# A change to a kernel

A Trainium2 kernel in raw Bass. Each change is traced through the code before it is run; then its result is given, and at the end why.

## The inputs

From the reference program:

~~~python
kernel_name = 'mk_flamingo_gated_d2_seqx_r8_112fb4'
~~~

The reference program's inputs, by name, type and shape:

~~~text
x: float32 [64, 64, 128]
ctx_1024: float32 [64, 64, 128]
g_xattn: float32 [2]
g_ffn: float32 [2]
L0_xattn_wq: float32 [128, 128]
L0_xattn_wk: float32 [128, 128]
L0_xattn_wv: float32 [128, 128]
L0_xattn_wo_w: float32 [128, 128]
L0_xattn_wo_b: float32 [128]
L0_ffn_gate_w: float32 [64, 128]
L0_ffn_gate_bias: float32 [64]
L0_ffn_Wg: float32 [64, 88, 128]
L0_ffn_Wu: float32 [64, 88, 128]
L0_ffn_Wd: float32 [64, 128, 88]
L0_ffn_Sg: float32 [176, 128]
L0_ffn_Su: float32 [176, 128]
L0_ffn_Sd: float32 [128, 176]
L1_xattn_W_q: float32 [128, 128]
L1_xattn_b_q: float32 [128]
L1_xattn_W_k: float32 [128, 128]
L1_xattn_b_k: float32 [128]
L1_xattn_W_v: float32 [128, 128]
L1_xattn_b_v: float32 [128]
L1_xattn_W_o: float32 [128, 128]
L1_xattn_b_o: float32 [128]
L1_ffn_Wg: float32 [128, 8]
L1_ffn_W1: float32 [8, 128, 512]
L1_ffn_b1: float32 [8, 512]
L1_ffn_W2: float32 [8, 512, 128]
L1_ffn_b2: float32 [8, 128]
~~~

## The kernel

This version passes the check below. Parts that the changes do not touch are left out, as marked.

~~~python
import numpy as np
from contextlib import ExitStack
import concourse.bass as bass
from concourse import mybir
ALU = mybir.AluOpType
ACT = mybir.ActivationFunctionType
AX = mybir.AxisListType
F32 = mybir.dt.float32
F32R = mybir.dt.float32r
BF16 = mybir.dt.bfloat16
I32 = mybir.dt.int32
U32 = mybir.dt.uint32
P = 128
BATCH, SEQ, D = 64, 64, 128
TOK = BATCH * SEQ
# ... lines 16 to 19 left out
GTOK = GB * SEQ
GROUPS = TOK // GTOK
LAGS = 6
STEPS = GROUPS + LAGS - 1
FULL = GROUPS + 2
STRIPS = 4
VW = HD + 1
E0, I0, TOPG0 = 64, 88, 4
RSCALE = 2.5
WROW = 2 * I0 + P
TILES = TOK // P
TOPK0 = 8
HALVES = 2
HGROUPS = GROUPS // HALVES
HTILES = TILES // HALVES
CAP = TOK // HALVES + P
BLOCKS = TOK // HALVES * TOPK0 // P + E0
DUMMIES = E0
# ... lines 38 to 40 left out
NB = 4
SHB = TILES // 2
HRTB = BLOCKS // NB
RTB = HALVES * HRTB
NBT = SHB + RTB
XR = 3
YR = 2
# ... lines 48 to 55 left out
LATER = 5
FIRST_SHIFT = 8
EARLY = 5
E1, F1 = 8, 512
SHARED = 176
ROUTED0 = E0 * I0
CHUNKS = ((ROUTED0 + SHARED) // P + 1, E1 * F1 // P)
CW = (3 * P, 2 * P)
# ... lines 64 to 70 stand in the diff
BATCHES1 = BLOCKS1 // NB
RT1 = HALVES * BATCHES1
NBLOCKS1 = HALVES * BLOCKS1
WRING = 4
FTILES = 4
LATE_Y = (1, 6)
# ... lines 77 to 83 stand in the diff
    c[:, C_ID:C_JM] = np.eye(P)
    c[:, C_JM:C_HM] = (row // 64)[:, None] == np.arange(2)
    c[:, C_HM:C_COS] = ((row % 32) // HD)[:, None] == np.arange(4)
    half = D // 2
# ... lines 88 to 98 left out
def spread_rows():
    row = np.arange(P)
# ... lines 101 to 104 left out
    for h in range(HALVES):
        b[0, B_BASE + h * E0:B_BASE + (h + 1) * E0] = e * (CAP - P)
        b[1, B_BASE + h * E0:B_BASE + (h + 1) * E0] = e * P
        b[2, B_BASE + h * E0:B_BASE + (h + 1) * E0] = h * E0 * (CAP - P)
        b[3, B_BASE + h * E0:B_BASE + (h + 1) * E0] = h * (HROWS - E0 * (CAP - P))
        b[:, B_AT + h * BLOCKS:B_AT + (h + 1) * BLOCKS] = np.arange(BLOCKS) + h * HROWS // P
        b[:, B_OFF + h * E0:B_OFF + (h + 1) * E0] = (e * CAP + h * HROWS) * D
        b[:, B_SHIFT + h * E0:B_SHIFT + (h + 1) * E0] = h * BLOCKS * P - (e * CAP + h * HROWS)
    b[:, B_ROW:B_AT] = np.arange(BLOCKS)
    k = np.zeros((P, K_END), np.float32)
    e = np.arange(E1)
    for h in range(HALVES):
        mine = slice(h * E1, (h + 1) * E1)
        k[0, K_BASE:K_AT][mine] = e * (CAP - P)
        k[1, K_BASE:K_AT][mine] = e * P
        k[2, K_BASE:K_AT][mine] = h * E1 * (CAP - P)
# ... lines 121 to 129 stand in the diff
    out_dram = out.rearrange("b s d -> (b s) d").rearrange("(t p) d -> p t d", p=P)
    with ExitStack() as ctx:
        def sb(name, shape, dt=F32):
            return ctx.enter_context(nc.sbuf_tensor(name, shape, dt))
        def sem(name):
            return ctx.enter_context(nc.semaphore(name))
        bank = [ctx.enter_context(nc.psum_tensor(f"bank{i}", [P, 512], F32)) for i in range(8)]
        score = bank[0:4]
        w0, w1, w2, w3 = bank[4:8]
# ... lines 139 to 150 stand in the diff
        band = sb("band", [P, 64], BF16)
        blk = sb("blk", [P, B_END])
        lei = sb("lei", [P, P], BF16)
        ones = sb("ones", [P, P], BF16)
# ... lines 155 to 161 stand in the diff
        wxflat = wx[:].rearrange("p e w -> p (e w)")
# ... lines 163 to 178 stand in the diff
        top8p = sb("top8p", [P, TILES, TOPK0])
        slot = sb("slot", [P, TILES, TOPK0], U32)
        wk = sb("wk", [P, TILES, TOPK0])
        gscale = sb("gscale", [P, 1])
# ... lines 183 to 185 left out
        tabT = sb("tails", [1, HALVES * E0], I32)
        nblkP = sb("nblkP", [E0, HALVES, P])
        shift_row = sb("shift_row", [P, HALVES, E0])
        blk1 = sb("blk1", [P, K_END])
        base1 = sb("base1", [P, HALVES, E1], BF16)
        total1 = sb("total1", [P, HALVES, E1], BF16)
        masks1 = sb("masks1", [P, 4, 3, E1], BF16)
# ... lines 193 to 202 stand in the diff
        tabW1, tabR1 = (tabs1[:, 2 * E1 + i * NBLOCKS1:2 * E1 + (i + 1) * NBLOCKS1] for i in range(2))
        top8y = sb("top8y", [P, HTILES, TOPK0])
        row_f = sb("row_f", [P, P])
        row_part = sb("row_part", [P, 3, P], BF16)
# ... lines 207 to 265 left out
        s_const, s_spread, s_ffw, s_out = sem("const_loaded"), sem("spread_loaded"), sem("mixture_loaded"), sem("out_stored")
        s_wexp, s_pad = sem("experts_loaded"), sem("pads_zeroed")
        s_tail, s_scat = [[sem(f"{n}{h}") for h in range(HALVES)] for n in ("tails_zeroed", "rows_scattered")]
        s_load = [sem(f"rows_loaded{i}") for i in range(XR)]
        s_store = [sem(f"rows_stored{i}") for i in range(YR)]
        s_gath = [sem(f"rows_gathered{i}") for i in range(4)]
# ... lines 272 to 278 left out
            return late_more[:, r - 4], s_more[r - 4], (n + 1) * TOPK0 * 16
        def rounds(r):
            return sum((i + 4) % LATE_RING == r for i in range(HTILES))
        b_xt, b_xtc, b_gu, b_act, b_h = sem("blk_xt"), sem("blk_xt_copied"), sem("blk_gate_up"), sem("blk_act"), sem("blk_hid")
# ... lines 283 to 289 stand in the diff
        l_xt, l_xtc, l_wc, l_up, l_act = sem("late_xt"), sem("late_xt_copied"), sem("late_w_copied"), sem("late_up"), sem("late_act")
        s_once, s_row = sem("gates_then_bias_row"), sem("bias_split")
        s_ctx, s_first = [sem(f"ctx_loaded{i}") for i in range(2)], sem("projections_loaded")
        l_y, l_yc, l_comb = sem("late_down"), sem("late_y_copied"), sem("late_combined")
        s_setup, s_half = sem("identities_made"), sem("half_made")
# ... lines 295 to 315 left out
        def registers(eng, table, at, n, top):
            _, values = nc.values_load_multi_w_load_instructions(
                table[:, at:at + n], engines=(eng.engine,), min_val=0, max_val=top,
                skip_runtime_bounds_check_because="the table holds clamped block numbers")
            return values
# ... lines 321 to 326 stand in the diff
                pre = f"L{L}_"
                for n, s in ((1, "k"), (0, "q")):
                    src = A[pre + "w" + s]
                    sp.dma_start(wqk[:, n, 0:src.shape[1]], src).then_inc(S["weights"], 16)
                sp.dma_start(wv[:], A[pre + "wv"]).then_inc(S["weights"], 16)
            def small(L, S):
                pre = f"L{L}_"
                if L == 0:
                    sp.dma_start(gates[:, 0:2], A["g_xattn"].rearrange("(a n) -> a n", a=1).to_broadcast([P, 2])).then_inc(S["others"], 16)
                    sp.dma_start(gates[:, 2:4], A["g_ffn"].rearrange("(a n) -> a n", a=1).to_broadcast([P, 2])).then_inc(S["others"], 16)
# ... lines 337 to 346 left out
            def load_x(part):
                t, end = PARTS[part]
                sp.dma_start(x[:, t * P:end * P].rearrange("p (t d) -> p t d", d=P), x_dram[:, t:end, :]).then_inc(s_x[part], 16)
            mixed = A["mix0"].rearrange("p (c w) -> p c w", w=CW[0])
            def load_piece(e, c, times, q, r, n):
# ... lines 352 to 354 left out
                sp.dma_start(wexp[q:q + n, experts, 2 * I0:WROW], mixed[r:r + n, chunks, 2 * P:3 * P]).then_inc(s_wexp, 16)
# ... lines 356 to 360 left out
            def load_mixture():
                mixed1 = A["mix1"].rearrange("p (e c a n) -> p e c a n", e=E1, c=FC, a=2)
                for e in range(E1):
# ... lines 364 to 388 stand in the diff
                    sp.wait_ge(b_xt, SHB + m - XR + 1)
# ... lines 390 to 395 stand in the diff
            sp.dma_start(blk[:], A["sel0"]).then_inc(s_spread, 16)
            sp.dma_start(blk1[:], A["sel1"]).then_inc(s_spread, 16)
            load_x(1)
            small(0, layers[0])
            for part in range(2, len(PARTS)):
                load_x(part)
            load_experts()
            sp.wait_ge(s_setup, 7)
# ... lines 404 to 410 stand in the diff
            for h in range(HALVES):
                sp.wait_ge(s_tab, h + 1)
                for e in range(0, E0, 4):
                    zero_tails(h * E0 + e, 4)
            sp.wait_ge(s_pad, HALVES * (DUMMIES + E1) * 16)
            sp.wait_ge(s_tail[0], E0 * 16)
            sp.wait_ge(s_scat[0], HTILES * TOPK0 * 16)
            sp.wait_ge(s_tab, 4)
            for m in range(RTB):
                if m == HRTB:
                    sp.wait_ge(s_tail[1], E0 * 16)
                    sp.wait_ge(s_scat[1], HTILES * TOPK0 * 16)
                load_rows(m)
                if m == HRTB // 2:
                    sp.wait_ge(s_slot, GROUPS * 2)
# ... lines 426 to 428 left out
            for h in range(HALVES):
                zero_late_tails(h)
                sp.wait_ge(l_tab, (3, 6)[h])
                sp.wait_ge(s_tail[h], (E0 + E1) * 16)
# ... lines 433 to 448 stand in the diff
            def attention(L):
                S = layers[L]
                pe.wait_ge(s_setup, 5)
                pe.wait_ge(S["weights"], (L + 1) * N_FIRST)
                if L:
                    pe.wait_ge(S["others"], N_OTHERS)
                    pe.matmul(w2[:, 384:512], bcol[:, 2:3].to_broadcast([P, P]), wo[:], start=True, stop=True).then_inc(s_once, 1)
                    pe.wait_ge(S["prep"], 1)
                mask, totals, bases = ((masks, total, base), (masks1, total1, base1))[L]
                masked, summed, ranked, keyed = ((s_mask, s_cum, s_rank, s_key), (l_mask, l_cum, l_rank, l_slot))[L]
                def step(j, f, m, v, b, r, k, piece=""):
                    F, M, V, B, R, K = j, j - 1, j - 2, j - 3, j - 4, j - 5
                    EL = (E0, E1)[L]
                    def scores():
# ... lines 463 to 466 left out
                        for half in range(2):
                            for side in range(2):
                                for u in range(4):
                                    rows = slice(32 * u, 32 * u + 32)
# ... lines 471 to 494 left out
                    def values(u):
# ... lines 496 to 500 left out
                        for pair in range(4):
                            h = u * 4 + pair % 2 * 2
                            at = pair // 2 * 8 * VW + (u % 2 * 4 + pair % 2 * 2) * VW
                            for b2 in range(2):
                                mm = pe.matmul(w2[b2 * SEQ:(b2 + 1) * SEQ, at:at + 2 * VW],
                                               work2[:, u % 2, pair * P + b2 * SEQ:pair * P + (b2 + 1) * SEQ],
                                               vm[:, V % 3, pair // 2 * 2 + b2, h:h + 2, :], start=True, stop=True,
                                               skip_group_check=True)
# ... lines 509 to 568 left out
                    def rank_rows():
# ... lines 570 to 579 left out
                        own, before = mask[:, K % 4, 0:2, :], mask[:, K % 4, 2, :].unsqueeze(1).to_broadcast([P, 2, EL])
# ... lines 581 to 614 left out
                return step
            def late_tables(h, part, w):
                if part == 0:
# ... lines 618 to 627 stand in the diff
                if part == 0:
                    pe.wait_ge(s_cum, GROUPS)
                    pe.wait_ge(s_key, GROUPS)
# ... lines 631 to 646 left out
            def experts():
                pe.wait_ge(s_wexp, N_EXP)
                ident = cst[:, C_ID:C_ID + P]
                offsets = {}
# ... lines 651 to 713 left out
            def late_experts(step):
                S = layers[1]
                pe.wait_ge(s_ffw, N_MIX)
                pe.wait_ge(l_tab, 3)
                pe.wait_ge(S["probs"], GROUPS * 4)
                pe.wait_ge(S["pt_copied"], GROUPS * 4)
                pe.wait_ge(S["o_done"], GROUPS * 2)
                ident = cst[:, C_ID:C_ID + P]
                offsets = {}
                def turn_rows(m):
                    pe.wait_ge(s_load[m % XR], (RTB // XR + m // XR + 1) * NB * 16)
# ... lines 725 to 731 stand in the diff
                    if i % NB == 0:
                        pe.wait_ge(l_xtc, m + 1)
                        offsets[m] = registers(pe, tabW1, m * NB, NB, (E1 - 1) * W1ROW)
# ... lines 735 to 775 left out
        def _(act):
            def attention(L):
# ... lines 778 to 788 left out
                def step(j, f, m, v, b, r, k, piece=""):
                    F, M, V, B, R, K = j, j - 1, j - 2, j - 3, j - 4, j - 5
# ... lines 791 to 892 left out
            def experts():
# ... lines 894 to 910 left out
                def store_rows(m):
                    act.wait_ge(b_yc, SHB + m + 1)
                    act.dma_start(ys[m * NB * P:(m + 1) * NB * P, :].rearrange("(b p) d -> p b d", p=P), yb[:, m % YR, :, :].bitcast(I32)).then_inc(s_store[m % YR], 16)
# ... lines 914 to 922 left out
            def late_experts(step):
                def copy_rows(m):
# ... lines 925 to 927 left out
                    act.activation(xgT1[:, m % 2, :, :].rearrange("p b n -> p (b n)"), bank[0][:, :], ACT.Copy).then_inc(l_xtc, 1)
                def gelus(i):
                    act.wait_ge(l_up, i + 1)
                    if i >= WRING:
                        act.wait_ge(l_y, i - WRING + 1)
                    for c in range(FC):
# ... lines 934 to 942 stand in the diff
                    m = i // NB
                    if i == 0: step(FULL, *has_group(FULL), "attn"); step(FULL, *has_group(FULL), "turn")
                    if i == 1: step(FULL, *has_group(FULL), "logits")
                    if i == 3: step(FULL, *has_group(FULL), "exp")
                    if i == 5: step(FULL, *has_group(FULL), "norm")
                    if i == 7: step(FULL + 1, *has_group(FULL + 1), "turn")
# ... lines 949 to 956 stand in the diff
        @block.vector
        def _(dve):
            dve.wait_ge(s_const, 16)
            dve.tensor_copy(idr[:], cst[:, C_ID:C_ID + P]).then_inc(s_setup, 1)
            dve.tensor_copy(idb[:], cst[:, C_ID:C_ID + P]).then_inc(s_setup, 1)
            dve.tensor_copy(band[:], cst[:, C_BAND:C_BAND + 64]).then_inc(s_setup, 1)
            dve.memset(ones[:], 1.0)
# ... lines 964 to 973 stand in the diff
                            cst[:, C_JM:C_JM + 2].unsqueeze(1).to_broadcast([P, 3 * GB * HEADS // 2, 2]))
            def attention(L):
                S = layers[L]
                E = (E0, E1)[L]
                def split_row():
                    at = L * 9
                    for i in range(3):
                        dve.wait_ge(s_row, at + 2 * i + 1)
# ... lines 982 to 1012 left out
                def step(j, f, m, v, b, r, k, piece=""):
                    F, M, V, B, R, K = j, j - 1, j - 2, j - 3, j - 4, j - 5
# ... lines 1015 to 1088 left out
                    def ranks(n):
                        done = R * (5, 4)[L] + (1 - L)
# ... lines 1091 to 1140 left out
                    def choose(n):
# ... lines 1142 to 1145 left out
                            dve.wait_ge(S["chain"], R * 6 + n)
                        if n == 0:
                            dve.wait_ge(S["route"], R * 4 + 4)
# ... lines 1149 to 1157 stand in the diff
                                                  ALU.mult)
                        elif n == 2:
                            a = dve.tensor_reduce(weights, parts, AX.X, ALU.add)
                        elif n == 3:
# ... lines 1162 to 1178 left out
                    def slot_late_rows(n):
                        spots = picked[:, 2:4, :, :]
                        if n == 0:
# ... lines 1182 to 1188 stand in the diff
                            dve.tensor_tensor(spots, chosen[:, K * 2:K * 2 + 2, :, :],
                                              w1[:, 384:384 + 2 * E1].rearrange("p (t e) -> p t e", e=E1).unsqueeze(2).to_broadcast([P, 2, TOPK1, E1]),
                                              ALU.mult).then_inc(l_place, 1)
                            if HGROUPS <= K < HGROUPS + 3:
                                late_tables(0, K - HGROUPS, w1)
                        else:
                            dve.wait_ge(l_place, K + 1)
                            dve.tensor_reduce(place1[:, K * 2:K * 2 + 2, :], spots, AX.X, ALU.add).then_inc(l_slot, 1)
                            dve.wait_ge(l_slot, K * 2 + 1)
                            dve.tensor_copy(slot1[:, K * 2:K * 2 + 2, :], place1[:, K * 2:K * 2 + 2, :]).then_inc(l_slot, 1)
                    def key_rows():
                        dve.wait_ge(s_rank, K + 1)
                        if K % HGROUPS == HGROUPS - 1:
                            tails = slice(K // HGROUPS * E0, (K // HGROUPS + 1) * E0)
# ... lines 1203 to 1281 left out
                    part_neg(0)
                    part_stats(1)
                    constants_spread()
                    part_neg(1)
# ... lines 1286 to 1292 stand in the diff
                    dve.wait_ge(l_nb, at + 1)
                    dve.tensor_scalar(n[1], n[0], ROUND, None, ALU.add).then_inc(l_nb, 1)
# ... lines 1295 to 1310 stand in the diff
                if part == 0:
                    dve.tensor_scalar(nblk[0:E0, 0, :], w2[0:E0, 0:HALVES], P / 2 - 0.5, 1.0 / P, ALU.add, ALU.mult).then_inc(s_nb, 1)
                    dve.wait_ge(s_nb, 1)
# ... lines 1314 to 1317 left out
                    for h in range(HALVES):
                        dve.tensor_copy(nblkP[:, h, :], nblk[0:E0, 2, h:h + 1].to_broadcast([E0, P])).then_inc(s_nb, 1)
# ... lines 1320 to 1330 left out
            def experts():
# ... lines 1332 to 1344 left out
                def add_shared(n):
                    dve.wait_ge(b_y, n + 1)
                    xt = x[:, n * 2 * P:(n + 1) * 2 * P]
                    dve.scalar_tensor_tensor(xt, bank[7][:, 0:2 * P], gates[:, 2:3], xt, ALU.mult, ALU.add).then_inc(b_yc, 1)
                def shift_keys(h, part):
                    tiles = slice(h * HTILES, (h + 1) * HTILES)
                    mine, moved = key[:, tiles, :], work2[:].rearrange("p a n -> p (a n)").rearrange("p (t e) -> p t e", e=E0)
                    at = 1 + h * 4
# ... lines 1353 to 1435 left out
            def combine(t):
                for part in range(PIECES):
                    combine_part(t, part)
            def combine_part(t, part):
                rows, ready, count = gathered(t)
# ... lines 1441 to 1443 left out
                xt = x[:, t * P:(t + 1) * P]
# ... lines 1445 to 1448 left out
            def late_experts(step):
                offsets = {}
                def copy_weights(i):
                    m, b = i // NB, i % NB
                    if i % BLOCKS1 == 0:
                        dve.wait_ge(l_tab, (3, 6)[i // BLOCKS1])
                    if i == 0:
                        dve.wait_ge(s_ffw, N_MIX)
                    if b == 0:
                        offsets[m] = registers(dve, tabW1, m * NB, NB, (E1 - 1) * W1ROW)
                    if i >= WRING:
                        dve.wait_ge(l_act, i - WRING + 1)
                    dve.tensor_copy(wcopy[:, i % WRING, :], wxflat[:, bass.ds(offsets[m][b], W1C)]).then_inc(l_wc, 1)
# ... lines 1462 to 1496 stand in the diff
                    if i in (16, 20, 24):
                        dve.wait_ge(l_sum, i // 4 - 3)
                        late_tables(1, i // 4 - 4, bank[7])
# ... lines 1500 to 1504 left out
                    if i == 6: step(FULL, *has_group(FULL), "weights")
                    if i == 9: step(FULL + 1, *has_group(FULL + 1), "logits")
                    if i == 10: step(FULL + 1, *has_group(FULL + 1), "slots")
# ... lines 1508 to 1518 stand in the diff
            attention(0)
            experts()
            late_experts(attention(1))
        @block.gpsimd
        def _(pool):
# ... lines 1524 to 1529 left out
            def gather(i):
# ... lines 1531 to 1540 left out
                if k == 0 and t - h * HTILES >= ring:
                    pool.wait_ge(s_comb, (t - ring + 1) * TOPK0)
                elif k == 0 and t - HTILES >= LATE_RING - 4:
                    pool.wait_ge(s_comb, (t - LATE_RING + 1) * TOPK0)
                rows, ready, _ = gathered(t)
                pool.indirect_dma_start(rows[:, k, :].bitcast(I32), None, ys,
                                        bass.IndirectOffsetOnAxis(ap=slot[:, t, k:k + 1], axis=0)).then_inc(ready, 16)
            def scatter_late(i):
                t, k = i // TOPK1, i % TOPK1
# ... lines 1550 to 1569 stand in the diff
                pool.wait_ge(S[done], unit * 2 + 1)
                pool.tensor_tensor(inverse, plus, mhalf[:, 0:plus.shape[1]], ALU.pow).then_inc(S[done], 1)
            def deviation2(S, g):
# ... lines 1573 to 1578 left out
            sent = 0
# ... lines 1580 to 1583 left out
            for j in range(3, GROUPS + 3):
                sent = scatter_some(EARLY, max(j - LAGS + 1, 0))
                deviation2(layers[0], j - 3)
                sent = scatter_some(EARLY, max(j - LAGS + 1, 0))
# ... lines 1588 to 1598 left out
            sent = 0
            def fetch_or_send(j, n):
                if fetched < TILES * TOPK0:
                    end = min(fetched + n, TILES * TOPK0)
                    for i in range(fetched, end):
                        gather(i)
                    return end, sent
                end = max(sent, min(sent + n, max(j - LAGS + 1, 0) * 2 * TOPK1))
                for i in range(sent, end):
                    scatter_late(i)
                return fetched, end
            for j in range(STEPS):
                fetched, sent = fetch_or_send(j, 2)
                for g in range(EARLY_GROUPS, GROUPS):
                    if late_stats_at(g) == j:
                        late_deviation(g)
                fetched, sent = fetch_or_send(j, LATER - 2)
                if 3 <= j < GROUPS + 3:
                    deviation2(layers[1], j - 3)
# ... lines 1618 to 1625 stand in the diff
    I = {k: np.asarray(v) for k, v in inputs.items()}
    swap = np.concatenate([np.arange(64, 128), np.arange(0, 64)])
    a = {"cst": constants(), "x": I["x"]}
# ... lines 1629 to 1641 left out
    rows = CHUNKS[0] * P
# ... lines 1643 to 1649 left out
    w1 = I["L1_ffn_W1"].transpose(1, 0, 2).reshape(D, CHUNKS[1], P)
# ... lines 1651 to 1663 left out
~~~

## The check

Each version is built for the chip and then run in the instruction-level simulator with its race detector on. The run must end, and the outputs must be finite and agree with the reference within bounds. A version can fail by a data race, a semaphore race, a deadlock, NaN or inf, wrong values, a read of memory that it has not written, or a refusal by the build. The simulator fills memory that was never written with NaN and refuses most reads of bytes that still belong to an earlier tile.

## Change 1, to the kernel above

~~~diff
--- before.py
+++ after.py
@@ -64,7 +64,8 @@
 PERIOD = 11 * P
 TOPK1 = 2
 FC = F1 // P
-W1C, W2C, W2B, W1ROW = F1 + FC, F1 + FC, 2 * F1 + FC, 2 * F1 + FC + P
+ROW1 = P + E1
+W1C, W2C, W2B, W1E, W1ROW = F1 + FC, F1 + FC, 2 * F1 + FC, 2 * F1 + FC + P, 2 * F1 + FC + ROW1
 BLOCKS1 = TOK // HALVES * TOPK1 // P + E1
 HROWS1 = E1 * CAP + E1 * P
 ROWS1 = HALVES * HROWS1
@@ -77,7 +78,7 @@
 PARTS = ((0, 2), (2, 8), (8, 16), (16, 24), (24, 32))
 C_ID, C_JM, C_HM, C_COS, C_SIN, C_BAND, C_TRI, C_END = 0, 128, 130, 134, 198, 262, 326, 390
 B_LE, B_LT, B_BASE, B_ROW, B_AT, B_OFF, B_SHIFT, B_END = 0, 128, 192, 320, 512, 896, 1024, 1152
-K_BASE, K_AT, K_OFF, K_SHIFT, K_NUM, K_END = 0, 16, 96, 112, 128, 130
+K_BASE, K_AT, K_OFF, K_NUM, K_BACK, K_NONE, K_ONE, K_END = 0, 16, 96, 112, 114, 146, 154, 218
 def constants():
     c = np.zeros((P, C_END), np.float32)
     row = np.arange(P)
@@ -121,9 +122,11 @@
         k[3, K_BASE:K_AT][mine] = h * (HROWS1 - E1 * (CAP - P))
         k[4, K_BASE:K_AT][mine] = -1
         k[:, K_AT + h * BLOCKS1:K_AT + (h + 1) * BLOCKS1] = np.arange(BLOCKS1) + h * HROWS1 // P
-        k[:, K_OFF:K_SHIFT][:, mine] = (e * CAP + h * HROWS1) * D
-        k[:, K_SHIFT:K_NUM][:, mine] = h * BLOCKS1 * P - (e * CAP + h * HROWS1)
-    k[:, K_NUM:K_END] = np.arange(TOPK1)
+        k[:, K_OFF:K_NUM][:, mine] = (e * CAP + h * HROWS1) * ROW1
+    k[:, K_NUM:K_BACK] = np.arange(TOPK1)
+    k[:, K_BACK:K_NONE] = (np.arange(TILES) * P + row[:, None]) * TOPK1
+    k[:, K_NONE:K_ONE] = TOK * TOPK1 + e * P + row[:, None]
+    k[:, K_ONE:K_END] = np.eye(E1).reshape(1, E1 * E1)
     return b, k
 def build(nc, A, out):
     x_dram = A["x"].rearrange("b s d -> (b s) d").rearrange("(t p) d -> p t d", p=P)
@@ -139,12 +142,12 @@
         xs = nc.dram_tensor("expert_rows", (ROWS, D), I32).ap()
         flat = xs.rearrange("r d -> (r d)")
         ys = nc.dram_tensor("expert_results", (HALVES * BLOCKS * P, D), I32).ap()
-        xs1 = nc.dram_tensor("expert_rows1", (ROWS1, D), I32).ap()
+        xs1 = nc.dram_tensor("expert_rows1", (ROWS1, ROW1), I32).ap()
         flat1 = xs1.rearrange("r d -> (r d)")
-        ys1 = nc.dram_tensor("expert_results1", (NBLOCKS1 * P, D), I32).ap()
+        ys1 = nc.dram_tensor("expert_results1", (TOK * TOPK1 + E1 * P, D), I32).ap()
         x = sb("x", [P, TOK])
-        xn2T = sb("xn2T", [P, TOK])
-        xn2all = xn2T[:].rearrange("p (t d) -> p t d", d=P)
+        xn2T = sb("xn2T", [P, TILES, ROW1])
+        xn2all = xn2T[:, :, 0:D]
         cst = sb("cst", [P, C_END])
         idr = sb("idr", [P, P], F32R)
         idb = sb("idb", [P, P], BF16)
@@ -155,7 +158,7 @@
         base = sb("base", [P, HALVES, E0], BF16)
         total = sb("total", [P, HALVES, E0], BF16)
         one = sb("one", [P, 2])
-        zero = sb("zero", [P, P])
+        zero = sb("zero", [P, ROW1])
         with nc.sbuf_tensor("wexp", [P, E0 + 2, WROW], F32) as wexp:
             wflat = wexp[:].rearrange("p e w -> p (e w)")
         wx = sb("wx", [P, E1, W1ROW])
@@ -163,16 +166,16 @@
         wcopy = sb("wcopy", [P, WRING, W1C])
         with nc.sbuf_tensor("late_more", [P, LATE_RING - 4, TOPK0, P], F32) as late_more:
             pass
-        xg1 = sb("xg1", [P, XR, NB, P])
+        xg1 = sb("xg1", [P, XR, NB, ROW1])
         xgT1 = sb("xgT1", [P, 2, NB, P])
         yb1 = sb("yb1", [P, YR, NB, P])
         chosen = sb("chosen", [P, TILES, TOPK1, E1])
         picked = sb("picked", [P, HTILES, TOPK1, E1])
-        filler = sb("filler", [P, (E0 + 2) * WROW - E1 * W1ROW - WRING * W1C - (XR + 2 + YR) * NB * P - TILES * TOPK1 * E1 * 3 // 2 - 4 * TOPK0 * P])
+        filler = sb("filler", [P, (E0 + 2) * WROW - E1 * W1ROW - WRING * W1C - XR * NB * ROW1 - (2 + YR) * NB * P - TILES * TOPK1 * E1 * 3 // 2 - 4 * TOPK0 * P])
         late_rows = sb("late_rows", [P, 2, 2, TOPK0, P])
-        yg = xn2T[:].rearrange("p (r k d) -> p r k d", r=4, k=TOPK0)
+        yg = xn2T[:].rearrange("p t w -> p (t w)")[:, 0:4 * TOPK0 * P].rearrange("p (r k d) -> p r k d", r=4, k=TOPK0)
         late_ring = late_rows[:].rearrange("p u t k d -> p (u t) k d")
-        yg1 = late_rows[:].rearrange("p u t k d -> p (u t k) d")
+        yg1 = late_rows[:].rearrange("p u t k d -> p (u t k d)").rearrange("p (t k d) -> p t k d", k=TOPK1, d=D)
         key = sb("key", [P, TILES, E0])
         wst = sb("wst", [P, TILES, E0])
         masks = sb("masks", [P, 4, 3, E0], BF16)
@@ -193,10 +196,9 @@
         wk1 = sb("wk1", [P, TILES, TOPK1])
         slot1 = sb("slot1", [P, TILES, TOPK1], U32)
         place1 = sb("place1", [P, TILES, TOPK1])
-        slot1y = sb("slot1y", [P, TILES, TOPK1], U32)
+        back = sb("back", [P, NBLOCKS1], U32)
+        backf = sb("backf", [P, 2, NB])
         nblk1 = sb("nblk1", [P, 4, HALVES])
-        nblkP1 = sb("nblkP1", [E1, HALVES, P])
-        shift1 = sb("shift1", [P, HALVES, E1])
         ends1 = sb("ends1", [E1, HALVES, BLOCKS1])
         tabs1 = sb("tabs1", [1, 2 * E1 + 2 * NBLOCKS1], I32)
         tabT1 = tabs1[:, 0:HALVES * E1]
@@ -283,7 +285,7 @@
         b_ht, b_htc, b_y, b_yc = sem("blk_ht"), sem("blk_ht_copied"), sem("blk_down"), sem("blk_y_copied")
         s_cnt, s_nb, s_tab = sem("blocks_summed"), sem("blocks_known"), sem("tables")
         s_mask, s_cum, s_rank, s_key, s_slot = sem("masked"), sem("summed"), sem("ranked"), sem("keyed"), sem("slotted")
-        s_shift, s_wk, s_norm, s_comb = sem("keys_shifted"), sem("weights_picked"), sem("weights_scaled"), sem("combined")
+        s_shift, s_wk, s_norm, s_comb = sem("keys_shifted"), sem("weights_picked"), sem("weights_scaled_then_ways_back"), sem("combined")
         s_x = [sem(f"x_loaded{i}") for i in range(len(PARTS))]
         l_mask, l_cum, l_rank, l_slot = sem("late_masked"), sem("late_summed"), sem("late_ranked"), sem("late_slotted")
         l_sum, l_nb, l_tab, l_place = sem("late_blocks_summed"), sem("late_blocks_known"), sem("late_tables"), sem("late_placed")
@@ -321,6 +323,11 @@
         def slots(step, steps):
             for j in range(steps):
                 step(j, *has_group(j))
+        STORED = [[((h * HRTB - u + YR - 1) // YR) * 16 for u in range(YR)] for h in range(1, HALVES + 1)]
+        GATHERED = [(HTILES // 4 + rounds(u)) * TOPK0 * 16 for u in range(YR)]
+        SCATTERED = [[GATHERED[u] + ((h * BATCHES1 - u + YR - 1) // YR) * NB * 16 for u in range(YR)] for h in range(1, HALVES + 1)]
+        def results_back(q):
+            return (s_store[q], STORED[1][q]) if q < YR else (s_ctx[q - YR], GROUPS * 16)
         @block.sync
         def _(sp):
             def first_weights(L, S):
@@ -364,25 +371,27 @@
                     sp.wait_ge(layers[1]["vp"], e + 1)
                     for a, at in ((0, 0), (1, W2C)):
                         sp.dma_start(wx[:, e, at:at + F1].rearrange("p (c n) -> p c n", c=FC), mixed1[:, e, :, a, :]).then_inc(s_ffw, 16)
+                sp.dma_start(wx[:, :, W1E:W1ROW], A["sel1"][:, K_ONE:K_END].rearrange("p (e n) -> p e n", e=E1)).then_inc(s_ffw, 16)
                 sp.dma_start(wx[:, :, F1:F1 + FC], A["b1"].rearrange("p (e c) -> p e c", e=E1)).then_inc(s_ffw, 16)
                 for e in range(E1):
-                    sp.dma_start(wx[:, e, W2B:W1ROW], A["L1_ffn_b2"][e:e + 1, :].to_broadcast([P, P])).then_inc(s_ffw, 16)
+                    sp.dma_start(wx[:, e, W2B:W1E], A["L1_ffn_b2"][e:e + 1, :].to_broadcast([P, P])).then_inc(s_ffw, 16)
             def zero_late_tails(h):
                 sp.wait_ge(l_tab, (1, 4)[h])
                 for e in range(0, E1, 4):
-                    for at in registers(sp, tabT1, h * E1 + e, 4, (ROWS1 - E1 * P - P) * D):
-                        sp.dma_start(flat1[bass.ds(at, P * D)].rearrange("(p d) -> p d", d=D), zero[:].bitcast(I32)).then_inc(s_tail[h], 16)
+                    for at in registers(sp, tabT1, h * E1 + e, 4, (ROWS1 - E1 * P - P) * ROW1):
+                        sp.dma_start(flat1[bass.ds(at, P * ROW1)].rearrange("(p d) -> p d", d=ROW1), zero[:].bitcast(I32)).then_inc(s_tail[h], 16)
             def load_late_rows(m):
                 if m == 0:
                     sp.wait_ge(s_comb, TILES * TOPK0)
                 if m >= XR:
                     sp.wait_ge(l_xt, m - XR + 1)
-                rows[m] = registers(sp, tabR1, m * NB, NB, (ROWS1 - P) * D)
+                    sp.wait_ge(s_norm, 4 * HALVES + 3 * (m - XR + 1))
+                rows[m] = registers(sp, tabR1, m * NB, NB, (ROWS1 - P) * ROW1)
                 for b in range(NB):
-                    sp.dma_start(xg1[:, m % XR, b, :].bitcast(I32), flat1[bass.ds(rows[m][b], P * D)].rearrange("(p d) -> p d", d=D)).then_inc(s_load[m % XR], 16)
+                    sp.dma_start(xg1[:, m % XR, b, :].bitcast(I32), flat1[bass.ds(rows[m][b], P * ROW1)].rearrange("(p d) -> p d", d=ROW1)).then_inc(s_load[m % XR], 16)
             def zero_tails(first_tail, n):
                 for at in registers(sp, tabT, first_tail, n, (ROWS - DUMMIES * P - P) * D):
-                    sp.dma_start(flat[bass.ds(at, P * D)].rearrange("(p d) -> p d", d=D), zero[:].bitcast(I32)).then_inc(s_tail[first_tail // E0], 16)
+                    sp.dma_start(flat[bass.ds(at, P * D)].rearrange("(p d) -> p d", d=D), zero[:, 0:D].bitcast(I32)).then_inc(s_tail[first_tail // E0], 16)
             rows = {}
             def load_rows(m):
                 if m >= XR:
@@ -390,6 +399,20 @@
                 rows[m] = registers(sp, tabR, m * NB, NB, (ROWS - P) * D)
                 for b in range(NB):
                     sp.dma_start(xg[:, m % XR, b, :].bitcast(I32), flat[bass.ds(rows[m][b], P * D)].rearrange("(p d) -> p d", d=D)).then_inc(s_load[m % XR], 16)
+            def load_results(h):
+                for u in range(YR):
+                    sp.wait_ge(s_gath[u], SCATTERED[h][u])
+                for q in range(HTILES // FTILES):
+                    t = h * HTILES + q * FTILES
+                    if h:
+                        sp.wait_ge(l_comb, (q + 1) * FTILES * TOPK1)
+                    sp.dma_start(yg1[:, q * FTILES:(q + 1) * FTILES, :, :].bitcast(I32),
+                                 ys1[t * P * TOPK1:(t + FTILES) * P * TOPK1, :].rearrange("(t p k) d -> p t k d", p=P, k=TOPK1)).then_inc(results_back(q)[0], 16)
+            def store_out(h):
+                for t in range(h * HTILES, (h + 1) * HTILES, FTILES):
+                    sp.wait_ge(l_comb, (t + FTILES) * TOPK1)
+                    sp.dma_start(out_dram[:, t:t + FTILES, :],
+                                 x[:, t * P:(t + FTILES) * P].rearrange("p (t d) -> p t d", d=P)).then_inc(s_out, 16)
             load_x(0)
             sp.dma_start(cst[:], A["cst"]).then_inc(s_const, 16)
             first_weights(0, layers[0])
@@ -404,7 +427,7 @@
             for h in range(HALVES):
                 for i in range(DUMMIES):
                     at = h * HROWS + E0 * CAP + i * P
-                    sp.dma_start(xs[at:at + P, :], zero[:].bitcast(I32)).then_inc(s_pad, 16)
+                    sp.dma_start(xs[at:at + P, :], zero[:, 0:D].bitcast(I32)).then_inc(s_pad, 16)
                 for i in range(E1):
                     at = h * HROWS1 + E1 * CAP + i * P
                     sp.dma_start(xs1[at:at + P, :], zero[:].bitcast(I32)).then_inc(s_pad, 16)
@@ -433,16 +456,15 @@
                 sp.wait_ge(s_scat[h], HTILES * (TOPK0 + TOPK1) * 16)
                 for m in range(h * BATCHES1, (h + 1) * BATCHES1):
                     load_late_rows(m)
-            for t in range(0, TILES, FTILES):
-                sp.wait_ge(l_comb, (t + FTILES) * TOPK1)
-                sp.dma_start(out_dram[:, t:t + FTILES, :],
-                             x[:, t * P:(t + FTILES) * P].rearrange("p (t d) -> p t d", d=P)).then_inc(s_out, 16)
+                    if m == BATCHES1 + 5:
+                        load_results(0)
+            store_out(0)
+            load_results(1)
+            store_out(1)
             sp.wait_ge(s_out, TILES // FTILES * 16)
         N_FIRST, N_OTHERS = 3 * 16, 6 * 16
-        N_MIX = (2 * E1 + 1 + E1) * 16
+        N_MIX = (2 * E1 + 2 + E1) * 16
         N_EXP = 26 * 3 * 16
-        STORED = [[((h * HRTB - u + YR - 1) // YR) * 16 for u in range(YR)] for h in range(1, HALVES + 1)]
-        STORED1 = [[STORED[1][u] + ((h * BATCHES1 - u + YR - 1) // YR) * 16 for u in range(YR)] for h in range(1, HALVES + 1)]
         @block.tensor
         def _(pe):
             ident = cst[:, C_ID:C_ID + P]
@@ -618,10 +640,9 @@
                     pe.wait_ge(l_cum, (h + 1) * HGROUPS)
                     return pe.matmul(w[0:E1, 0:1], total1[:, h, :], ones[:, 0:1], start=True, stop=True, skip_group_check=True)
                 if part == 1:
-                    pe.wait_ge(l_nb, h * 7 + 5)
-                    pe.matmul(w[0:E1, 1:2], blk[0:E1, B_LE:B_LE + E1], nblk1[0:E1, 2, h:h + 1], start=True, stop=True, skip_group_check=True)
-                    return pe.matmul(w[:, 128:128 + E1], nblkP1[:, h, :], blk[0:E1, B_LT:B_LT + E1], start=True, stop=True, skip_group_check=True)
-                pe.wait_ge(l_nb, h * 7 + 7)
+                    pe.wait_ge(l_nb, h * 5 + 4)
+                    return pe.matmul(w[0:E1, 1:2], blk[0:E1, B_LE:B_LE + E1], nblk1[0:E1, 2, h:h + 1], start=True, stop=True, skip_group_check=True)
+                pe.wait_ge(l_nb, h * 5 + 5)
                 pe.matmul(w[0:1, 192:192 + BLOCKS1], one[0:E1, 0:1], ends1[:, h, :], start=True, stop=True, skip_group_check=True)
                 return pe.matmul(w[0:1, 256:256 + BLOCKS1], nblk1[0:E1, 3, h:h + 1], ends1[:, h, :], start=True, stop=True, skip_group_check=True)
             def block_tables(part):
@@ -725,7 +746,7 @@
                     if m:
                         pe.wait_ge(l_xtc, m)
                     for b in range(NB):
-                        mm = pe.transpose(bank[0][:, b * P:(b + 1) * P], xg1[:, m % XR, b, :], ident)
+                        mm = pe.transpose(bank[0][:, b * P:(b + 1) * P], xg1[:, m % XR, b, 0:D], ident)
                     mm.then_inc(l_xt, 1)
                 def up(i):
                     m = i // NB
@@ -934,9 +955,6 @@
                         a = act.activation(hT1[:, i % WRING, c, :], bank[2 + i % 3][:, c * P:(c + 1) * P], ACT.Gelu_apprx_tanh,
                                            bias=wcopy[:, i % WRING, F1 + c:F1 + c + 1])
                     a.then_inc(l_act, 1)
-                def store_rows(m):
-                    act.wait_ge(l_yc, m + 1)
-                    act.dma_start(ys1[m * NB * P:(m + 1) * NB * P, :].rearrange("(b p) d -> p b d", p=P), yb1[:, m % YR, :, :].bitcast(I32)).then_inc(s_store[m % YR], 16)
                 copy_rows(0)
                 for i in range(NBLOCKS1):
                     gelus(i)
@@ -949,8 +967,6 @@
                     if i == 8: step(FULL + 1, *has_group(FULL + 1), "logits")
                     if i == 9: step(FULL + 1, *has_group(FULL + 1), "exp")
                     if i % NB == 1 and m + 1 < RT1: copy_rows(m + 1)
-                    if i % NB == 3 and m: store_rows(m - 1)
-                store_rows(RT1 - 1)
             attention(0)
             experts()
             late_experts(attention(1))
@@ -964,10 +980,11 @@
             dve.memset(one[:], 1.0)
             dve.memset(masks[:, 0, 2, :], 0.0).then_inc(s_setup, 1)
             dve.memset(masks1[:, 0, 2, :], 0.0)
-            dve.memset(zero[:], 0.0).then_inc(s_setup, 1)
+            dve.memset(zero[:, 0:D], 0.0)
             def constants_spread():
                 dve.wait_ge(s_spread, 32)
                 dve.tensor_copy(lei[:], blk[:, B_LE:B_LE + P]).then_inc(s_setup, 1)
+                dve.tensor_copy(zero[:, D:ROW1], blk1[:, K_NONE:K_ONE]).then_inc(s_setup, 1)
                 dve.tensor_copy(base1[:].rearrange("p h e -> p (h e)"), blk1[:, K_BASE:K_AT])
                 dve.tensor_copy(base[:].rearrange("p h e -> p (h e)"), blk[:, B_BASE:B_ROW]).then_inc(s_setup, 1)
             dve.tensor_copy(vm[:].rearrange("p a b h x -> p (a b h) x")[:, :, HD].rearrange("p (n t) -> p n t", t=2),
@@ -1149,9 +1166,11 @@
                             if R > 3:
                                 dve.wait_ge(l_rank, R - 3)
                             ranked = rank[:].rearrange("p (t e) -> p t e", e=E1)
+                            dve.tensor_tensor(xn2T[:, R * 2:R * 2 + 2, D:ROW1], ranked,
+                                              blk1[:, K_BACK + R * 2:K_BACK + R * 2 + 2].unsqueeze(2).to_broadcast([P, 2, E1]), ALU.add)
                             dve.tensor_scalar(masks1[:, R % 4, 0:2, :], ranked, float(TOPK1), None, ALU.is_lt).then_inc(l_mask, 1)
                             a = dve.tensor_tensor(one_hot, ranked.unsqueeze(2).to_broadcast([P, 2, TOPK1, E1]),
-                                                  blk1[:, K_NUM:K_END].unsqueeze(1).unsqueeze(3).to_broadcast([P, 2, TOPK1, E1]), ALU.is_equal)
+                                                  blk1[:, K_NUM:K_BACK].unsqueeze(1).unsqueeze(3).to_broadcast([P, 2, TOPK1, E1]), ALU.is_equal)
                         elif n == 1:
                             dve.wait_ge(S["a2v"], R + 1)
                             a = dve.tensor_tensor(parts, one_hot, sc[:, 0:2 * E1].rearrange("p (t e) -> p t e", e=E1).unsqueeze(2).to_broadcast([P, 2, TOPK1, E1]),
@@ -1182,7 +1201,7 @@
                             dve.wait_ge(l_rank, K + 1)
                             if K % HGROUPS == HGROUPS - 1:
                                 tails = slice(K // HGROUPS * E1, (K // HGROUPS + 1) * E1)
-                                dve.scalar_tensor_tensor(tabT1[:, tails], w1[0:1, 0:E1], float(D), blk1[0:1, K_OFF + tails.start:K_OFF + tails.stop],
+                                dve.scalar_tensor_tensor(tabT1[:, tails], w1[0:1, 0:E1], float(ROW1), blk1[0:1, K_OFF + tails.start:K_OFF + tails.stop],
                                                          ALU.mult, ALU.add).then_inc(l_tab, 1)
                             if K:
                                 dve.wait_ge(l_slot, K * 2)
@@ -1286,7 +1305,7 @@
                 slots(step, FULL if L else STEPS)
                 return step
             def late_tables(h, part, w):
-                at = h * 7
+                at = h * 5
                 if part == 0:
                     n = [nblk1[0:E1, i, h:h + 1] for i in range(4)]
                     dve.tensor_scalar(n[0], w[0:E1, 0:1], P / 2 - 0.5, 1.0 / P, ALU.add, ALU.mult).then_inc(l_nb, 1)
@@ -1295,16 +1314,13 @@
                     dve.wait_ge(l_nb, at + 2)
                     dve.tensor_scalar(n[2], n[1], -ROUND, None, ALU.add).then_inc(l_nb, 1)
                     dve.wait_ge(l_nb, at + 3)
-                    dve.tensor_copy(nblkP1[:, h, :], n[2].to_broadcast([E1, P])).then_inc(l_nb, 1)
-                    dve.tensor_scalar(n[3], n[2], -float(P * D), float(CAP * D), ALU.mult, ALU.add).then_inc(l_nb, 1)
+                    dve.tensor_scalar(n[3], n[2], -float(P * ROW1), float(CAP * ROW1), ALU.mult, ALU.add).then_inc(l_nb, 1)
                 elif part == 1:
-                    dve.scalar_tensor_tensor(shift1[:, h, :], w[:, 128:128 + E1], float(P), blk1[:, K_SHIFT + h * E1:K_SHIFT + (h + 1) * E1],
-                                             ALU.mult, ALU.add).then_inc(l_nb, 1)
                     dve.tensor_scalar(ends1[:, h, :], blk[0:E1, B_ROW:B_ROW + BLOCKS1], w[0:E1, 1:2], None, ALU.is_ge).then_inc(l_nb, 1)
                 else:
                     mine = slice(h * BLOCKS1, (h + 1) * BLOCKS1)
                     dve.tensor_scalar(tabW1[:, mine], w[0:1, 192:192 + BLOCKS1], float(E1 - 1), float(W1ROW), ALU.min, ALU.mult).then_inc(l_tab, 1)
-                    dve.scalar_tensor_tensor(tabR1[:, mine], blk1[0:1, K_AT + mine.start:K_AT + mine.stop], float(P * D), w[0:1, 256:256 + BLOCKS1],
+                    dve.scalar_tensor_tensor(tabR1[:, mine], blk1[0:1, K_AT + mine.start:K_AT + mine.stop], float(P * ROW1), w[0:1, 256:256 + BLOCKS1],
                                              ALU.mult, ALU.add).then_inc(l_tab, 1)
             def block_tables(part):
                 dve.wait_ge(s_cnt, part + 1)
@@ -1462,35 +1478,32 @@
                 def keep_rows(m):
                     dve.wait_ge(l_y, (m + 1) * NB)
                     if m >= YR:
-                        dve.wait_ge(s_store[m % YR], STORED[1][m % YR] + m // YR * 16)
+                        dve.wait_ge(s_gath[m % YR], GATHERED[m % YR] + m // YR * NB * 16)
                     for b in range(NB):
                         a = dve.tensor_tensor(yb1[:, m % YR, b, :], bank[LATE_Y[m % 2]][:, b * P:(b + 1) * P], wxflat[:, bass.ds(offsets[m][b] + W2B, P)], ALU.add)
                     a.then_inc(l_yc, 1)
-                def place_rows(h, part):
-                    mine = slice(h * HTILES, (h + 1) * HTILES)
-                    done = GROUPS + h * 4
-                    moves = picked[:]
-                    if part == 0:
-                        dve.wait_ge(l_nb, h * 7 + 7)
-                        dve.wait_ge(l_slot, GROUPS * 2)
-                        dve.tensor_tensor(moves, chosen[:, mine, :, :], shift1[:, h, :].unsqueeze(1).unsqueeze(2).to_broadcast([P, HTILES, TOPK1, E1]),
-                                          ALU.mult).then_inc(l_place, 1)
-                    elif part == 1:
-                        dve.wait_ge(l_place, done + 1)
-                        dve.tensor_reduce(top8y[:, :, 0:TOPK1], moves, AX.X, ALU.add).then_inc(l_place, 1)
-                    elif part == 2:
-                        dve.wait_ge(l_place, done + 2)
-                        dve.tensor_tensor(place1[:, mine, :], place1[:, mine, :], top8y[:, :, 0:TOPK1], ALU.add).then_inc(l_place, 1)
-                    else:
-                        dve.wait_ge(l_place, done + 3)
-                        dve.tensor_copy(slot1y[:, mine, :], place1[:, mine, :]).then_inc(l_place, 1)
+                def find_back(m):
+                    own = picked[:, 8:10, :, :].rearrange("p t k e -> p (t k) e")
+                    done = 4 * HALVES + 3 * m
+                    dve.wait_ge(s_load[m % XR], (RTB // XR + m // XR + 1) * NB * 16)
+                    if m:
+                        dve.wait_ge(s_norm, done)
+                    for b in range(NB):
+                        a = dve.tensor_tensor(own[:, b, :], xg1[:, m % XR, b, D:ROW1], wxflat[:, bass.ds(offsets[m][b] + W1E, E1)], ALU.mult)
+                    a.then_inc(s_norm, 1)
+                    dve.wait_ge(s_norm, done + 1)
+                    dve.tensor_reduce(backf[:, m % 2, :], own, AX.X, ALU.add).then_inc(s_norm, 1)
+                    dve.wait_ge(s_norm, done + 2)
+                    dve.tensor_copy(back[:, m * NB:(m + 1) * NB], backf[:, m % 2, :]).then_inc(s_norm, 1)
                 def combine(t):
-                    dve.wait_ge(s_gath[t % 4], ((HTILES // 4 + rounds(t % 4)) * TOPK0 + (t // 4 + 1) * TOPK1) * 16)
+                    q, n = t % HTILES // FTILES, t // HTILES
+                    ready, before = results_back(q)
+                    dve.wait_ge(ready, before + (n + 1) * 16)
                     xt = x[:, t * P:(t + 1) * P]
                     for k in range(TOPK1):
                         if k:
                             dve.wait_ge(l_comb, t * TOPK1 + k)
-                        dve.scalar_tensor_tensor(xt, yg1[:, t % 4 * TOPK1 + k, :], wk1[:, t, k:k + 1], xt, ALU.mult, ALU.add).then_inc(l_comb, 1)
+                        dve.scalar_tensor_tensor(xt, yg1[:, t % HTILES, k, :], wk1[:, t, k:k + 1], xt, ALU.mult, ALU.add).then_inc(l_comb, 1)
                 for i in range(3):
                     copy_weights(i)
                 for i in range(NBLOCKS1):
@@ -1508,11 +1521,10 @@
                     if i == 11: step(FULL + 1, *has_group(FULL + 1), "choose")
                     if i == 12: step(FULL + 1, *has_group(FULL + 1), "weights")
                     if i == 14: step(FULL + 2, *has_group(FULL + 2), "slots")
-                    if 26 <= i < 30: place_rows(0, i - 26)
-                    if 30 <= i < 34: place_rows(1, i - 30)
+                    if i % NB == 2: find_back(i // NB)
                     if i % NB == NB - 1: keep_rows(i // NB)
-                    if i >= BLOCKS1 + 6 and i % 2 == 0 and (i - BLOCKS1 - 6) // 2 < HTILES:
-                        combine((i - BLOCKS1 - 6) // 2)
+                    if 0 <= i - BLOCKS1 - 16 < HTILES:
+                        combine(i - BLOCKS1 - 16)
                 for t in range(HTILES, TILES):
                     combine(t)
                 dve.wait_ge(l_comb, TILES * TOPK1)
@@ -1550,20 +1562,16 @@
                 if i % (2 * TOPK1) == 0:
                     pool.wait_ge(l_slot, (t // 2 + 1) * 2)
                 pool.indirect_dma_start(xs1, bass.IndirectOffsetOnAxis(ap=slot1[:, t, k:k + 1], axis=0),
-                                        xn2all[:, t, :].bitcast(I32), None).then_inc(s_scat[t // HTILES], 16)
-            def gather_late(i):
-                t, k = i // TOPK1, i % TOPK1
-                h = t // HTILES
-                if i == 0:
+                                        xn2T[:, t, :].bitcast(I32), None).then_inc(s_scat[t // HTILES], 16)
+            def send_back(m):
+                pool.wait_ge(s_norm, 4 * HALVES + 3 * (m + 1))
+                pool.wait_ge(l_yc, m + 1)
+                if m == 0:
                     pool.wait_ge(s_comb, TILES * TOPK0)
-                if i % (HTILES * TOPK1) == 0:
-                    pool.wait_ge(l_place, GROUPS + (h + 1) * 4)
-                    for u in range(YR):
-                        pool.wait_ge(s_store[u], STORED1[h][u])
-                if k == 0 and t > 3:
-                    pool.wait_ge(l_comb, (t - 3) * TOPK1)
-                pool.indirect_dma_start(yg1[:, t % 4 * TOPK1 + k, :].bitcast(I32), None, ys1,
-                                        bass.IndirectOffsetOnAxis(ap=slot1y[:, t, k:k + 1], axis=0)).then_inc(s_gath[t % 4], 16)
+                for b in range(NB):
+                    i = m * NB + b
+                    pool.indirect_dma_start(ys1, bass.IndirectOffsetOnAxis(ap=back[:, i:i + 1], axis=0),
+                                            yb1[:, m % YR, b, :].bitcast(I32), None).then_inc(s_gath[m % YR], 16)
             def deviation(S, ready, done, unit, var, plus, inverse):
                 pool.wait_ge(S[ready], unit + 1)
                 pool.tensor_scalar(plus, var, EPS, None, ALU.add).then_inc(S[done], 1)
@@ -1618,8 +1626,8 @@
                 fetched, sent = fetch_or_send(j, (FILL_GATHERS[j] if j < 3 else 2 * LATER) - LATER)
             for i in range(sent, TILES * TOPK1):
                 scatter_late(i)
-            for i in range(TILES * TOPK1):
-                gather_late(i)
+            for m in range(RT1):
+                send_back(m)
 def kernel(**inputs):
     import concourse.bacc as _bacc
     from concourse.bass_utils import run_bass_kernel_spmd as _run
~~~

### Trace

1. Hunks in order.
 - Constants: `ROW1 = P + E1` = 136, `W1E` = 1156, `W1ROW` = 1164. K columns are relaid, with `K_BACK`, `K_NONE` and `K_ONE` new.
 - DRAM: `xs1` rows are 136 wide; `ys1` has 8192+1024 rows.
 - SBUF: `xn2T` becomes [P,32,136], `zero` [P,136], `xg1` 136 wide; `filler`, `yg` and `yg1` change; `back` and `backf` are new; `slot1y`, `nblkP1` and `shift1` go.
 - Semaphores: `s_norm` is extended; `s_store` and `s_ctx` gain result loads; `s_gath` now counts scatters.
 - SP: one more mixture load, `load_results`, `store_out`.
 - PE: `l_nb` thresholds, transpose of columns 0:D. ACT: `store_rows` removed.
 - DVE: `s_setup` increments moved, way-back columns, `late_tables`, `find_back`, `combine`. Pool: `send_back` replaces `gather_late`.

2. Constant layout. `K_OFF` is 96..112, `K_NUM` 112..114, `K_BACK` 114..146 (32 tiles), `K_NONE` 146..154, `K_ONE` 154..218 (64). Each assigned array has that width, and `row` and `e` exist in the function. The largest index is 8192+7·128+127 = 9215, exact in fp32 and inside the 9216 rows of `ys1`.

3. Overlay in the `wexp` space: 66·304 = 20064 floats. `wx` takes 8·1164 = 9312, `wcopy` 2064, `xg1` 12·136 = 1632, `xgT1` and `yb1` 2048, `chosen` and `picked` 768, `late_rows` 4096. The sum is 19920, so `filler` is 144, positive, and `late_rows` still starts at 15968. Outside the overlay, growth is 256+8+80+8+88 floats against 336 removed, a net 104 floats (416 bytes). The total cannot be formed.

4. Does `yg` still fit `xn2T`? It takes the first 4096 of 4352 floats, but tile boundaries no longer match ring boundaries: tile 7 spans 952..1088 and crosses ring 1. Whether a fine-grained wait relied on the old match sits in left-out lines. The printed names put second-half results in `late_ring` and `late_more`, which leaves `yg` to the first half. Unprinted uses of `xn2T` or a flattened `xn2all` cannot be judged.

5. `s_setup`. Before, idr, idb, band and masks gave 4, zero 5, lei 6, base 7. Now lei is 5, the `zero[:, D:ROW1]` copy 6, base 7. SP's `wait_ge(s_setup, 7)` covers both parts of `zero`, since VectorE is strict FIFO and base comes last. PE's `wait_ge(s_setup, 5)` now waits for lei, which needs `s_spread` 32. SP issues those loads before its own `s_setup` wait. A cycle would need VectorE to wait on PE before `constants_spread()`; the printed neighbours are `part_neg(0)` and `part_stats(1)`, x statistics. No printed cycle exists.

6. Way-back columns. `xn2T[:, R*2:R*2+2, D:ROW1] = ranked + K_BACK` gives rank_e + 2·token in column e. It follows the `route` wait, and blk1 is loaded. Shapes are [P,2,8] throughout. The scatter waits `l_slot (t//2+1)*2`, produced later on VectorE, so the bytes are complete. The scatter source is [P,136] into rows of 136. For the chosen expert, rank is k, and the destination is 2·token+k. That matches `(t p k) d`.

7. Tables. `l_nb` per half: n0=1, n1=2, n2=3, n3=4, ends=5. PE waits 4 then 5, and half 1 starts at 5. Addresses use ROW1 everywhere; the largest is 36864·136 = 5013504, below 2^24. The value 136·(2176−128n) needs more significant bits than the old 128 scale, but the operands `nblk1` and `ends1` belong to an fp32 matmul, so no bf16 rounding is printed.

8. Mixture count: 16+1+1+8 = 26 loads, and `N_MIX` is (16+2+8)·16. The one-hot slice lies at 1156..1164 of each expert and is covered by VectorE's `s_ffw` wait. The last register offset 7·1164+1156+8 = 9312 ends exactly at the buffer.

9. `find_back`, m=0 at i=2: it waits `s_load[0]` (32+0+1)·64, the count PE uses. The product goes to `picked[:, 8:10]` as [P,4,8]. Then `s_norm` 9 permits the reduce, 10 the copy, and 11 is final. m=1 waits 11 first, so `own` is free. m=19 begins at 65 and ends at 68. `offsets[m]` was loaded by `copy_weights`, which runs three ahead. SP's reload of slot m%3 waits both `l_xt` and `8+3*(m-2)`, exactly the end of `find_back(m-3)`. The base of 8 from layer 0 rests on left-out lines; the name and `4 * HALVES` agree.

10. `send_back(m)` waits 8+3(m+1) and `l_yc` m+1, so indices and data exist. `keep_rows(2)` waits `GATHERED[0]+64`, all four DMAs of m=0; `keep_rows(19)` waits `GATHERED[1]+9·64`. A later batch on that semaphore cannot be sent until the earlier one is complete, so no partial sums mix.

11. `load_results(0)` comes after `load_late_rows(15)`. It waits five batches on each of `s_gath[0]` and `s_gath[1]`: m=0..9. The load of 15 needs `find_back(12)` at i=50; `keep_rows(9)` is at i=39; `combine(0)` is at i=56. No earlier VectorE item needs a load past 15. Then 16..19 are freed by `find_back(13)` at i=54 and on. There is no cycle. `late_rows` was freed by `s_comb` 256, waited at m=0.

12. `results_back`: q=0,1 use `s_store` after 48·16; q=2,3 use `s_ctx` after 256. Sixteen groups, two layers and two semaphores give 16 loads each, so 256 holds if each group loads once; the loads are left out. For half 1 SP waits `l_comb` 8,16,24,32 before overwriting yg1, and `combine(16)` waits +32. The order is closed.

13. Do the scattered rows collide? Token rows are unique. A tail in one block has fewer than 128 consecutive `K_NONE` rows, unique in one DMA. Yet unused blocks of a half all clamp to expert 7, so for example blocks 36..39 in one batch would all write rows 9088..9215, with nothing between the four DMAs. The Trainium skill's page "DMA: Bandwidth & Descriptors" says that two DMAs on one engine or queue are not ordered. These rows are never read: `load_results` stops at 8192, and the contents are equal anyway. Values are safe. A strict detector resolving indirect addresses would call this write-against-write a race.

14. How strict is it? The passing code ran `gather_late` over `ys1` beside stores of the other half, so a whole-tensor view of indirect accesses is excluded. Either real rows are resolved or indirect sides are skipped. The printed lines do not decide this.

15. Weighing: counts, sizes and waits close, and no certain fault appears. The riskiest access is the `ys1` scatter: its read side is closed by `sp.wait_ge(s_gath[u], SCATTERED[h][u])`, while duplicate dummy rows stay unordered. A data race on those rows is the leading possible failure, followed by unseen uses of `xn2T`. The forecast is a pass, with moderate confidence.

Verdict before the run: it passes the check (chance of passing: 64 in 100).

### Result

The version deadlocked.

~~~text
DeadlockException: Deadlock detected!
simulate(): machine quiescent with 5 timeline(s) still parked — deadlock:
  Core 0: DVE waits for PL, PL waits for DVE.
  Core 0: DVE is stuck at I-31785 (FusedRegOps, just before kernel.py:1483): rows_gathered0 (Sem115) is 768 and must be >= 832. PL I-30370 (DMACopy, kernel.py:1573) would add 16, but comes 10 instructions after I-30354, where PL is stuck; 39 more instructions would add to it.
  Core 0: PL is stuck at I-30354 (RegisterMove, just before kernel.py:1564): late_slotted (Sem151) is 30 and must be >= 32. DVE I-26615 (TensorReduce, kernel.py:1215) would add 1, but comes 23 instructions after I-31785, where DVE is stuck; 1 more instruction would add to it.
  Core 0: PE is stuck at I-15805 (EventSemaphore, just before kernel.py:760): late_w_copied (Sem158) is 15 and must be >= 16. DVE I-26573 (TensorCopy, kernel.py:1477) would add 1, but comes 9 instructions after I-31785, where DVE is stuck; 64 more instructions would add to it.
  Core 0: SP is stuck at I-3336 (TensorLoad, kernel.py:319): weights_scaled_then_ways_back (Sem141) is 17 and must be >= 20. DVE I-26641 (TensorTensor, kernel.py:1492) would add 1, but comes 33 instructions after I-31785, where DVE is stuck; 50 more instructions would add to it.
  Core 0: ACT is stuck at I-21203 (EventSemaphore, just before kernel.py:955): late_up (Sem159) is 15 and must be >= 16. PE I-15809 (Matmult, kernel.py:760) would add 1, but comes 4 instructions after I-15805, where PE is stuck; 64 more instructions would add to it.
~~~

## Trying a fix

DVE is in `keep_rows(2)` at i=11, waiting for `rows_gathered0` to go from 768 to 832, the four scatters of `send_back(0)`. PL stands before them in `scatter_late(60)`, where `late_slotted` is 30 and must be 32. Those last two increments come from `step(FULL + 2, ..., "slots")` at i=14 on DVE, behind its wait. The parked PE, SP and ACT follow from DVE. The change set this off by making `keep_rows` wait on Pool scatters while placing every `send_back` after the last `scatter_late`. A repair can issue `send_back(0)` before group 15's scatters. `keep_rows(3)` comes at i=15, so `send_back(1)` may stay behind them. Reordering Pool keeps both ring waits and leaves the order of the interleaved layer steps alone.

~~~diff
--- before.py
+++ after.py
@@ -1626,6 +1626,8 @@
                 fetched, sent = fetch_or_send(j, (FILL_GATHERS[j] if j < 3 else 2 * LATER) - LATER)
             for i in range(sent, TILES * TOPK1):
+                if i == (TILES - 2) * TOPK1:
+                    send_back(0)
                 scatter_late(i)
-            for m in range(RT1):
+            for m in range(1, RT1):
                 send_back(m)
 def kernel(**inputs):
~~~

`sent` cannot pass 60 at j=20, so `send_back(0)` is issued exactly once. It needs only `find_back(0)` at i=2, `keep_rows(0)` at i=3 and the finished combines. Group 14's slots come at i=10, before the blocked wait. Counts and space do not change. The remaining risk is a hidden fault: duplicate dummy rows of `ys1` scattered without order, or left-out uses of `s_ctx` and `picked`. That leaves moderate confidence. Chance of passing: 66 in 100.

The patched version failed with a data race.

~~~text
RaceCondition: Single-core race (core 0)
WRITE(expert_results1) without proper synchronization with prior op WRITE(expert_results1) that updates rows_gathered0 to 1088, but this WRITE only waited on rows_gathered0 >= 1024. Both are SDMA packets (numbered per (queue, engine) ring, over the whole run, in the order their producers registered them): prior is packet #611 on SWDGE queue 0 (qPoolDynamic) engine 3; current is packet #612 on SWDGE queue 0 (qPoolDynamic) engine 0: different SDMA engines of one queue, and nothing but a waited semaphore orders packets across engines. Remedy: wait the earlier DMA's semaphore before issuing the la [cut]
[cut]
~~~

### A second try, on top of the first

The deadlock is gone, and a race that it hid now shows. `GATHERED[0]` is 768. `keep_rows(8)` waited for 1024; batch 8 brings `rows_gathered0` to 1088, so the earlier write is block 35 and the later one likely block 36. A half has 40 blocks and at least 32 are used. Every unused block is clamped to expert 7, whose last column sends its rows to 9088..9215, as the tail of expert 7 also does. `send_back` puts nothing between these scatters, and `keep_rows` orders only batches two apart. Each scatter that follows one of blocks 32 to 39 of a half must wait for that scatter, across batches and into the second half too. Waits cure every such pair without another constant column in the full SBUF layout. The message is cut.

~~~diff
--- before.py
+++ after.py
@@ -1571,4 +1571,7 @@
                 for b in range(NB):
                     i = m * NB + b
+                    if m and (i - 1) % BLOCKS1 >= BLOCKS1 - E1:
+                        last, piece = (i - 1) // NB, (i - 1) % NB
+                        pool.wait_ge(s_gath[last % YR], GATHERED[last % YR] + (last // YR * NB + piece + 1) * 16)
                     pool.indirect_dma_start(ys1, bass.IndirectOffsetOnAxis(ap=back[:, i:i + 1], axis=0),
                                             yb1[:, m % YR, b, :].bitcast(I32), None).then_inc(s_gath[m % YR], 16)
~~~

Block 36 now waits for 768 + 20·16 = 1088, the count in the message. Within the chain one scatter is in flight at a time, and its semaphore's earlier batch was already awaited by `keep_rows`, so no partial sums mix. Pool waits only on DMAs it has issued, so no cycle arises. Used token rows and tails of different experts are distinct. What remains is a fault later in the run, in `load_results` or its reused semaphores, whose older uses are left out. Chance of passing: 77 in 100.

The patched version passed the check.

The run confirms the check passes with both patches; it was not run on a chip. The moved `send_back(0)` cures the deadlock. The waits order the shared rows but add more than needed: "into the second half too" is false, since block 40 cannot be expert 7's and shares no row with block 39. They give up overlap among those scatters. "the full SBUF layout" is a guess; no printed total shows it.

## Why change 1 failed

The rule comes from the code: Pool issues in program order, so a wait ahead of a releasing instruction also delays the release. Before the change `keep_rows` waited for ACT's `store_rows`, outside Pool's queue; VectorE waited for Pool's late gathers only in `combine`, from i = 46. A chip would hang too: the Trainium skill's "Debugging Trainium Hangs" lists unsatisfiable semaphore waits as a cause.

The second rule: two DMAs that write the same DRAM rows are not ordered by sharing one queue; wherever their order matters, put a waited semaphore between them; the check asks for an order even where nobody reads the rows. Before the change each batch stored its own slice, `ys1[m * NB * P:(m + 1) * NB * P, :]`, so unused blocks shared no rows. The change replaced the slice by a computed row number that repeats. The outputs did not depend on that order, since those rows hold equal contents and `load_results` stops before them. The waits of the second patch are therefore needed for the check and change no output.

The trace in hindsight. Step 10 missed the deadlock: "so indices and data exist. `keep_rows(2)` waits `GATHERED[0]+64`, all four DMAs of m=0". Those counts hold, but the step assumed that Pool could reach `send_back(0)` by i = 11. Comparing 14, where group 15's slots come, with 11 shows the cycle. Step 11's "There is no cycle" holds only for the result loads it examined, and step 15's "no certain fault appears" is false.

Step 13 found the second fault before any run. Step 14 left open whether the detector resolves the real rows; the race report shows that it does not skip the indirect writes, and the patched version passes with only the scatters around the shared rows ordered. Step 13 should therefore have weighed against a pass, although the values are safe.

To carry over. When a buffer's release moves to another engine's queue, locate the releasing instruction in that queue and compare every wait ahead of it with the point at which the waiting engine would supply it; matching semaphore counts is not enough. When a store becomes a scatter, check dummy rows for repeats across DMAs as strictly as rows that are read.
